# A GpSimd copy into a new SBUF scratch tile after each chunk of four row gathers in the regular layer-2 program

A Trainium2 kernel in raw Bass, reviewed for correctness before it was run.

## The reference

~~~python
import numpy as np
import jax
import jax.numpy as jnp
def _softmax(x, axis=-1):
    return jax.nn.softmax(x, axis=axis)
def _gelu(x):
    return jax.nn.gelu(x, approximate=True)
def _silu(x):
    return jax.nn.silu(x)
def _sigmoid(x):
    return jax.nn.sigmoid(x)
def _layernorm(x, axis=-1, eps=1e-05):
    m = jnp.mean(x, axis=axis, keepdims=True)
    v = jnp.var(x, axis=axis, keepdims=True)
    return (x - m) / jnp.sqrt(v + eps)
def _scatter_add(tgt, idx, src, axis=0):
    return tgt.at[idx].add(src)
def _segment_sum(src, seg, n):
    return jax.ops.segment_sum(src, seg, n)
kernel_name = 'mk_gnn_resnorm_d4_gnn_r8_4e34e4'
def setup_inputs(seed: int=0):
    np.random.seed(seed)
    _w = jnp.asarray
    def _rec_inputs():
        import jax
        import jax.numpy as jnp
        _gk = jax.random.key(seed)
        x = -0.000202 + 1 * jax.random.normal(jax.random.fold_in(_gk, 1), (6250, 128), jnp.float32)
        _s = jax.random.randint(jax.random.fold_in(_gk, 2), (50000,), 0, 6250, jnp.int32)
        _d = jax.random.randint(jax.random.fold_in(_gk, 3), (50000,), 0, 6250, jnp.int32)
        _loop = jnp.arange(6250, dtype=jnp.int32)
        src = jnp.concatenate([_s, _d, _loop])
        dst = jnp.concatenate([_d, _s, _loop])
        _o = jnp.argsort(dst, stable=True)
        src = src[_o]
        dst = dst[_o]
        edge_type_2 = jax.random.randint(jax.random.fold_in(_gk, 13), (106250,), 0, 2, jnp.int32)
        edge_weight = jax.random.uniform(jax.random.fold_in(_gk, 14), (106250,), jnp.float32, 0.0, 1)
        return (x, src, dst, edge_type_2, edge_weight)
    x, src, dst, edge_type_2, edge_weight = _rec_inputs()
    def _L0_gnn_setup():
        import jax, jax.numpy as jnp
        import numpy as np
        N_NODES = 6250
        N_EDGES = 80000
        HIDDEN = 128
        LN_EPS = 1e-05
        key = jax.random.key(seed)
        k_h, k_e, k_w1, k_w2 = jax.random.split(key, 4)
        s = 1.0 / np.sqrt(HIDDEN)
        return {'h': jax.random.normal(k_h, (N_NODES, HIDDEN), dtype=jnp.float32), 'edge_index': jax.random.randint(k_e, (2, N_EDGES), 0, N_NODES, dtype=jnp.int32), 'W1': jax.random.normal(k_w1, (HIDDEN, HIDDEN), dtype=jnp.float32) * s, 'b1': jnp.zeros((HIDDEN,), dtype=jnp.float32), 'W2': jax.random.normal(k_w2, (HIDDEN, HIDDEN), dtype=jnp.float32) * s, 'b2': jnp.zeros((HIDDEN,), dtype=jnp.float32), 'eps': jnp.zeros((), dtype=jnp.float32), 'gamma': jnp.ones((HIDDEN,), dtype=jnp.float32), 'beta': jnp.zeros((HIDDEN,), dtype=jnp.float32)}
    _L0_gnn_all = _L0_gnn_setup()
    _L0_gnn_in = {k: v for k, v in _L0_gnn_all.items() if k in ('W1', 'b1', 'W2', 'b2', 'eps', 'gamma', 'beta')}
    del _L0_gnn_all
    def _L1_gnn_setup():
        import jax, jax.numpy as jnp
        import numpy as np
        N_NODES = 12500
        N_EDGES = 200000
        D_IN, D_HID, D_OUT = (128, 256, 128)
        def _l2norm(v, eps=1e-12):
            n = jnp.linalg.norm(v, axis=-1, keepdims=True)
            return v / jnp.maximum(n, eps)
        def _priv_conv(h, src, dst, n, Wl, bl, Wr, scale):
            xn = _l2norm(h)
            agg = jax.ops.segment_sum(xn[src], dst, num_segments=n)
            h_norm = jnp.linalg.norm(h, axis=-1, keepdims=True)
            out = _l2norm(agg) * h_norm * scale
            out = out @ Wl + bl + h @ Wr
            return _l2norm(out)
        key = jax.random.key(seed)
        ks = jax.random.split(key, 8)
        x = jax.random.normal(ks[0], (N_NODES, D_IN), dtype=jnp.float32)
        edge_index = jax.random.randint(ks[1], (2, N_EDGES), 0, N_NODES, dtype=jnp.int32)
        Wl0 = jax.random.normal(ks[2], (D_IN, D_HID), dtype=jnp.float32) * 0.05
        bl0 = jnp.zeros((D_HID,), dtype=jnp.float32)
        Wr0 = jax.random.normal(ks[3], (D_IN, D_HID), dtype=jnp.float32) * 0.05
        Wl1 = jax.random.normal(ks[4], (D_HID, D_OUT), dtype=jnp.float32) * 0.05
        bl1 = jnp.zeros((D_OUT,), dtype=jnp.float32)
        Wr1 = jax.random.normal(ks[5], (D_HID, D_OUT), dtype=jnp.float32) * 0.05
        scale0 = jnp.ones((), dtype=jnp.float32)
        scale1 = jnp.ones((), dtype=jnp.float32)
        return {'x': x, 'edge_index': edge_index, 'Wl0': Wl0, 'bl0': bl0, 'Wr0': Wr0, 'Wl1': Wl1, 'bl1': bl1, 'Wr1': Wr1, 'scale0': scale0, 'scale1': scale1}
    _L1_gnn_all = _L1_gnn_setup()
    _L1_gnn_in = {k: v for k, v in _L1_gnn_all.items() if k in ('Wl0', 'bl0', 'Wr0', 'Wl1', 'bl1', 'Wr1', 'scale0', 'scale1')}
    del _L1_gnn_all
    def _L2_gnn_setup():
        import jax, jax.numpy as jnp
        import numpy as np
        N_NODES = 6250
        N_EDGES = 100000
        HID = 128
        key = jax.random.key(seed)
        ks = jax.random.split(key, 10)
        s_msg = 1.0 / np.sqrt(2 * HID + 1)
        s_u1 = 1.0 / np.sqrt(2 * HID)
        s_u2 = 1.0 / np.sqrt(HID)
        return {'z': jax.random.normal(ks[0], (N_NODES, HID), dtype=jnp.float32), 'edge_weight': jax.random.uniform(ks[1], (N_EDGES,), dtype=jnp.float32), 'edge_src': jax.random.randint(ks[2], (N_EDGES,), 0, N_NODES), 'edge_dst': jax.random.randint(ks[3], (N_EDGES,), 0, N_NODES), 'Wm': jax.random.normal(ks[4], (2 * HID + 1, HID), dtype=jnp.float32) * s_msg, 'bm': jax.random.normal(ks[5], (HID,), dtype=jnp.float32) * s_msg, 'W1': jax.random.normal(ks[6], (2 * HID, HID), dtype=jnp.float32) * s_u1, 'b1': jax.random.normal(ks[7], (HID,), dtype=jnp.float32) * s_u1, 'W2': jax.random.normal(ks[8], (HID, HID), dtype=jnp.float32) * s_u2, 'b2': jax.random.normal(ks[9], (HID,), dtype=jnp.float32) * s_u2}
    _L2_gnn_all = _L2_gnn_setup()
    _L2_gnn_in = {k: v for k, v in _L2_gnn_all.items() if k in ('Wm', 'bm', 'W1', 'b1', 'W2', 'b2')}
    del _L2_gnn_all
    def _L3_gnn_setup():
        import jax, jax.numpy as jnp
        import numpy as np
        IN_DIM = 128
        OUT_DIM = 128
        N_NODES = 1250
        N_EDGES = 80000
        key = jax.random.key(seed)
        ks = jax.random.split(key, 9)
        X = jax.random.normal(ks[0], (N_NODES, IN_DIM), dtype=jnp.float32)
        edge_index = jax.random.randint(ks[1], (2, N_EDGES), 0, N_NODES, dtype=jnp.int64)
        edge_types = jax.random.randint(ks[2], (N_EDGES,), 0, 2, dtype=jnp.int64)
        s = 1.0 / np.sqrt(IN_DIM)
        W_data = jax.random.uniform(ks[3], (OUT_DIM, IN_DIM), minval=-s, maxval=s, dtype=jnp.float32)
        b_data = jax.random.uniform(ks[4], (OUT_DIM,), minval=-s, maxval=s, dtype=jnp.float32)
        W_control = jax.random.uniform(ks[5], (OUT_DIM, IN_DIM), minval=-s, maxval=s, dtype=jnp.float32)
        b_control = jax.random.uniform(ks[6], (OUT_DIM,), minval=-s, maxval=s, dtype=jnp.float32)
        W_self = jax.random.uniform(ks[7], (OUT_DIM, IN_DIM), minval=-s, maxval=s, dtype=jnp.float32)
        b_self = jax.random.uniform(ks[8], (OUT_DIM,), minval=-s, maxval=s, dtype=jnp.float32)
        return {'X': X, 'edge_index': edge_index, 'edge_types': edge_types, 'W_data': W_data, 'b_data': b_data, 'W_control': W_control, 'b_control': b_control, 'W_self': W_self, 'b_self': b_self}
    _L3_gnn_all = _L3_gnn_setup()
    _L3_gnn_in = {k: v for k, v in _L3_gnn_all.items() if k in ('W_data', 'b_data', 'W_control', 'b_control', 'W_self', 'b_self')}
    del _L3_gnn_all
    return {'x': x, 'src': src, 'dst': dst, 'edge_type_2': edge_type_2, 'edge_weight': edge_weight, 'L0_gnn_W1': _L0_gnn_in['W1'], 'L0_gnn_b1': _L0_gnn_in['b1'], 'L0_gnn_W2': _L0_gnn_in['W2'], 'L0_gnn_b2': _L0_gnn_in['b2'], 'L0_gnn_eps': _L0_gnn_in['eps'], 'L0_gnn_gamma': _L0_gnn_in['gamma'], 'L0_gnn_beta': _L0_gnn_in['beta'], 'L1_gnn_Wl0': _L1_gnn_in['Wl0'], 'L1_gnn_bl0': _L1_gnn_in['bl0'], 'L1_gnn_Wr0': _L1_gnn_in['Wr0'], 'L1_gnn_Wl1': _L1_gnn_in['Wl1'], 'L1_gnn_bl1': _L1_gnn_in['bl1'], 'L1_gnn_Wr1': _L1_gnn_in['Wr1'], 'L1_gnn_scale0': _L1_gnn_in['scale0'], 'L1_gnn_scale1': _L1_gnn_in['scale1'], 'L2_gnn_Wm': _L2_gnn_in['Wm'], 'L2_gnn_bm': _L2_gnn_in['bm'], 'L2_gnn_W1': _L2_gnn_in['W1'], 'L2_gnn_b1': _L2_gnn_in['b1'], 'L2_gnn_W2': _L2_gnn_in['W2'], 'L2_gnn_b2': _L2_gnn_in['b2'], 'L3_gnn_W_data': _L3_gnn_in['W_data'], 'L3_gnn_b_data': _L3_gnn_in['b_data'], 'L3_gnn_W_control': _L3_gnn_in['W_control'], 'L3_gnn_b_control': _L3_gnn_in['b_control'], 'L3_gnn_W_self': _L3_gnn_in['W_self'], 'L3_gnn_b_self': _L3_gnn_in['b_self']}
def reference(x, src, dst, edge_type_2, edge_weight, L0_gnn_W1, L0_gnn_b1, L0_gnn_W2, L0_gnn_b2, L0_gnn_eps, L0_gnn_gamma, L0_gnn_beta, L1_gnn_Wl0, L1_gnn_bl0, L1_gnn_Wr0, L1_gnn_Wl1, L1_gnn_bl1, L1_gnn_Wr1, L1_gnn_scale0, L1_gnn_scale1, L2_gnn_Wm, L2_gnn_bm, L2_gnn_W1, L2_gnn_b1, L2_gnn_W2, L2_gnn_b2, L3_gnn_W_data, L3_gnn_b_data, L3_gnn_W_control, L3_gnn_b_control, L3_gnn_W_self, L3_gnn_b_self):
    import jax
    import jax.numpy as jnp
    def _L0_gnn_ref(h, edge_index, W1, b1, W2, b2, eps, gamma, beta):
        import jax, jax.numpy as jnp
        import numpy as np
        N_NODES = 6250
        N_EDGES = 80000
        HIDDEN = 128
        LN_EPS = 1e-05
        src, dst = (edge_index[0], edge_index[1])
        agg = jax.ops.segment_sum(h[src], dst, num_segments=h.shape[0])
        z = (1.0 + eps) * h + agg
        z = jax.nn.relu(z @ W1.T + b1)
        h_conv = z @ W2.T + b2
        h_res = h_conv + h
        mu = jnp.mean(h_res, axis=-1, keepdims=True)
        var = jnp.var(h_res, axis=-1, keepdims=True)
        h_norm = (h_res - mu) * jax.lax.rsqrt(var + LN_EPS) * gamma + beta
        return jax.nn.relu(h_norm)
    def _L1_gnn_ref(x, edge_index, Wl0, bl0, Wr0, Wl1, bl1, Wr1, scale0, scale1):
        import jax, jax.numpy as jnp
        import numpy as np
        N_NODES = 12500
        N_EDGES = 200000
        D_IN, D_HID, D_OUT = (128, 256, 128)
        def _l2norm(v, eps=1e-12):
            n = jnp.linalg.norm(v, axis=-1, keepdims=True)
            return v / jnp.maximum(n, eps)
        def _priv_conv(h, src, dst, n, Wl, bl, Wr, scale):
            xn = _l2norm(h)
            agg = jax.ops.segment_sum(xn[src], dst, num_segments=n)
            h_norm = jnp.linalg.norm(h, axis=-1, keepdims=True)
            out = _l2norm(agg) * h_norm * scale
            out = out @ Wl + bl + h @ Wr
            return _l2norm(out)
        n = x.shape[0]
        loops = jnp.arange(n, dtype=edge_index.dtype)
        src = jnp.concatenate([edge_index[0], loops])
        dst = jnp.concatenate([edge_index[1], loops])
        h = _priv_conv(x, src, dst, n, Wl0, bl0, Wr0, scale0)
        h = jax.nn.relu(h)
        h = _priv_conv(h, src, dst, n, Wl1, bl1, Wr1, scale1)
        return h
    def _L2_gnn_ref(z, edge_weight, edge_src, edge_dst, Wm, bm, W1, b1, W2, b2):
        import jax, jax.numpy as jnp
        import numpy as np
        N_NODES = 6250
        N_EDGES = 100000
        HID = 128
        n, H = z.shape
        Wd, Ws, ww = (Wm[:H], Wm[H:2 * H], Wm[2 * H])
        msgs = z[edge_dst] @ Wd + z[edge_src] @ Ws + edge_weight[:, None] * ww[None, :] + bm
        agg = jax.ops.segment_max(msgs, edge_dst, num_segments=n)
        deg = jax.ops.segment_sum(jnp.ones_like(edge_weight), edge_dst, num_segments=n)
        agg = jnp.where(deg[:, None] > 0, agg, jnp.zeros((), dtype=z.dtype))
        W1a, W1b = (W1[:H], W1[H:])
        hidden = jax.nn.relu(z @ W1a + agg @ W1b + b1)
        return hidden @ W2 + b2
    def _L3_gnn_ref(X, edge_index, edge_types, W_data, b_data, W_control, b_control, W_self, b_self):
        import jax, jax.numpy as jnp
        import numpy as np
        IN_DIM = 128
        OUT_DIM = 128
        N_NODES = 1250
        N_EDGES = 80000
        src, dst = (edge_index[0], edge_index[1])
        Xs = X[src]
        m_data = Xs @ W_data.T + b_data
        m_ctrl = Xs @ W_control.T + b_control
        msg = jnp.where((edge_types == 0)[:, None], m_data, m_ctrl)
        agg = jax.ops.segment_sum(msg, dst, num_segments=X.shape[0])
        out = agg + (X @ W_self.T + b_self)
        return jax.nn.relu(out)
    edge_index = jnp.stack([src, dst])
    x = _layernorm(x + _L0_gnn_ref(x, edge_index, L0_gnn_W1, L0_gnn_b1, L0_gnn_W2, L0_gnn_b2, L0_gnn_eps, L0_gnn_gamma, L0_gnn_beta), axis=-1)
    x = _layernorm(x + _L1_gnn_ref(x, edge_index, L1_gnn_Wl0, L1_gnn_bl0, L1_gnn_Wr0, L1_gnn_Wl1, L1_gnn_bl1, L1_gnn_Wr1, L1_gnn_scale0, L1_gnn_scale1), axis=-1)
    x = _layernorm(x + _L2_gnn_ref(x, edge_weight, src, dst, L2_gnn_Wm, L2_gnn_bm, L2_gnn_W1, L2_gnn_b1, L2_gnn_W2, L2_gnn_b2), axis=-1)
    x = _layernorm(x + _L3_gnn_ref(x, edge_index, edge_type_2, L3_gnn_W_data, L3_gnn_b_data, L3_gnn_W_control, L3_gnn_b_control, L3_gnn_W_self, L3_gnn_b_self), axis=-1)
    return x
_drawn_inputs = setup_inputs
def setup_inputs(seed=0):
    import zlib
    import numpy as np
    out = dict(_drawn_inputs(seed))
    spreads = {'L0_gnn_b1': (0.0, 0.696),
     'L0_gnn_b2': (0.0, 0.363),
     'L0_gnn_gamma': (1.0, 0.2),
     'L0_gnn_beta': (0.0, 0.1),
     'L1_gnn_bl0': (0.0, 2.0),
     'L1_gnn_bl1': (0.0, 0.1)}
    factors = {'edge_weight': 8.0, 'L1_gnn_Wr0': 24.597, 'L3_gnn_b_self': 3.918, 'L1_gnn_Wl0': 12.572}
    for name, (base, spread) in spreads.items():
        noise = np.random.default_rng([zlib.crc32(name.encode()), seed]).standard_normal(out[name].shape)
        drawn = base * np.exp(spread * noise) if base else spread * noise
        out[name] = jnp.asarray(drawn.astype(out[name].dtype))
    for name, factor in factors.items():
        out[name] = (out[name] * factor).astype(out[name].dtype)
    return out
~~~

## The kernel before

This version passed the check below.

Parts that the change does not touch are left out, as marked.

~~~python
from contextlib import ExitStack
import numpy as np
import concourse.bass as bass
from concourse import mybir
F32 = mybir.dt.float32
BF16 = mybir.dt.bfloat16
I32 = mybir.dt.int32
AX_X = mybir.AxisListType.X
ALU = mybir.AluOpType
ACT = mybir.ActivationFunctionType
P = 128
H = 128
H2 = 256
N = 6250
E = 106250
NT = -(-N // P)
NP = NT * P
N_ET = -(-E // P)
STEPS = N_ET + NT - 1
SC = -(-STEPS // P)
ROWS = SC * P
LAG = NT - 1
RING = 64
SLOT = 264
UP = 136
AHEAD = RING - LAG
REGULAR_RING = 32
GROUPS = (4,) * 11 + (3, 1, 1)
START = [sum(GROUPS[:g]) for g in range(len(GROUPS) + 1)]
NG = len(GROUPS)
GMAX = max(GROUPS)
OH_BATCH = 4
OH_RING = 3 * OH_BATCH
REGS = 8
ADD_LAG = 2
PAIR = 2
NO_NODE = 8192
BIG = 3.3895313892515355e38
LN_EPS = 1e-5
NORM_EPS2 = 1e-24
CH = 4
NCH = -(-N_ET // CH)
TURN, BACK = 2, 3
TURNS_OF_MAX = (2, 6)
MASKS = 3
WINDOW = 64
HOT_RING = 3
END_MARGIN, TILE_MARGIN = 6, 4
DONE_BY = [min(STEPS, -(-START[g + 1] * STEPS // NT) + END_MARGIN) for g in range(NG - 1)] + [STEPS]
NEWEST = [min(s, N_ET - 1, s * N_ET // STEPS + TILE_MARGIN) for s in range(STEPS)]
OLDEST = [max(0, s - (NT - 1), s * N_ET // STEPS - TILE_MARGIN) for s in range(STEPS)]
# ... lines 52 to 56 left out
STAGES = {
# ... lines 58 to 65 left out
LAYERS = tuple(STAGES)
PIECES = ("hi", "rest", "mid", "lo")
REGULAR = {
# ... lines 69 to 75 left out
DENSE = ("l0", "l1a", "l1b", "l3")
POS = 7
HALF = 4 * POS
REC_STEP, REC = 4, 64
WIN_EDGES = REC - REC_STEP + 1
PAIRS = NP // 4
SETS = 2 * -(-PAIRS // P)
TILE_PAIRS = P // 4
HALF_PAIRS = TILE_PAIRS // 2
KEYS = 2 * NT
UNITS = 8
UNITS_AT = ((0, 1), (2,), (3,), (4, 5), (6,), (7,), ())
ONEHOT_RING = 3
QUARTER = HALF_PAIRS // 2
FEW = (1, 4, 7, 10, 13, 16, 18, 21, 24, 27, 30, 33, 36, 38, 41, 44, 46)
MORE = tuple(sorted(FEW + (3, 12, 23, 32, 47)))
MANY = tuple(sorted(MORE + (9, 26, 40)))
GATHERED = {"l0": FEW, "l1a": FEW, "l1b": MANY, "l3": MORE}
COUNTED = tuple(j for j in range(NT) if j not in FEW)
LEFT = tuple(j for j in range(NT) if j not in MANY)
TYPED = tuple(j for j in range(NT) if j not in MORE)
SPAN = 18
SPAN_EDGES = SPAN * P - REC_STEP + 1
SPANS = -(-len(MANY) * SPAN // P)
WSETS = SPANS + SETS
HALF_SETS = WSETS // 2
WINDOW_CHUNKS = ((0, HALF_SETS - SPANS), (HALF_SETS - SPANS, SETS))
TURNS = [(a, min(a + 4, SETS // 2)) for a in range(0, SETS // 2, 4)]
TURN_AT = {4 + 2 * n: (1 + n // 3, n % 3) for n in range(3 * (len(TURNS) - 1))}
WEIGHTS_AT = 12
PLACES_AT = 24
PARKED = 2 + 5
FIRST_BANKS = ((0, 1), (2, 3))
FIRST_SLAB_AT = (150, 156)
FIRST_TYPE_AT = (176, 180)
FIRST_HOT_AT = (194, 198)
SOURCES = ((22, 28), (28, 35), (35, 42), (42, 44)), ((0, 7), (7, 14), (14, 21), (21, 22)), ((44, 47), (47, 48), (48, 49))
PREPARED = ("compared", "tile_index", "mask", "bounds", "step_tile", "bad", "flag", "slots", "bases")
PREPARED_BY_TENSOR = ("counted", "spread", "bad_summed", "slots_turned")
SLOTS = {"l0": 14, "l1a": 14, "l1b": 14, "l3": 14}
BATCH = 6
JUNKS = 3
LEAD, REST = {"l0": 4, "l1a": 2, "l1b": 2, "l3": 7}, 2
TRAIL = {"l0": 14, "l1a": 14, "l1b": 7, "l3": 0}
BEGUN = {"l0": "l1a", "l1a": "l1b"}
STRETCH_US = {"l0": 1.75, "l1a": 1.14, "l1b": 2.58, "l3": 2.28}
STEP_US = {"l0": 0.16, "l1a": 0.16, "l1b": 0.37, "l3": 0.16}
STAGE_US, SINGLE_US = 0.75, 0.55
GROUP_US = {"turn": 1.0, "xturn": 1.0, "hturn": 1.3, "copy": 1.2, "hcopy": 1.6, "first": 2.0, "second": 1.6, "relu": 2.0,
            "bias": 1.6, "squares": 2.2, "squares1": 2.4, "squares2": 2.4, "scale": 1.6, "stats": 2.0, "stats2": 2.0,
            "normalise": 1.8, "normalise2": 1.8, "affine": 2.6, "table": 1.6, "residual": 1.6, "load": 2.0}
FREEING = {"l0": "residual", "l1a": "residual", "l1b": "table", "l3": "residual"}
# ... lines 128 to 243 left out
def l2_slots(regular):
    slots, done = [], 0
    for c in range(NCH + 1):
        places = []
        for most in (1, 1, 1, STEPS) if c < NCH else (STEPS,):
            at, end = done, min(STEPS, done + most)
            while done < end and (NEWEST[done] if regular else min(done, N_ET - 1)) < (c * CH if c < NCH else N_ET):
                done += 1
            places.append(range(at, done))
        slots.append(places)
    return slots
def chunk_tiles(c):
    return range(c * CH, min((c + 1) * CH, N_ET))
class Plan:
    def __init__(self, k, layer, regular):
# ... lines 259 to 281 left out
    def selected(self, g):
        return self.k.sem("l2_selected"), NEWEST[DONE_BY[g] - 1] // CH + 1
    def newest(self, s):
        return NEWEST[s] if self.regular else min(s, N_ET - 1)
# ... lines 286 to 307 left out
SHARED_STORES = {"pieces1": ("pieces", 1), "nodes": ("h1wr1", 1), "l3": ("l2", 1), "l3b": ("pieces", 2)}
OUTPUTS = {"l0": ("l1a",), "l1a": ("l1b", "h1wr1"), "l1b": ("l2",), "l2": ("l3",)}
REGULAR_OUTPUTS = {"l2": ("l3", "l3b"), "l0": ("pieces",), "l1a": ("h1wr1", "pieces1"), "l1b": ("l2", "nodes")}
# ... lines 311 to 319 left out
def tensor_step(k, p, s, cols, n_banks, newest_ready):
    T = k.nc.tensor
# ... lines 322 to 340 left out
def vector_add(k, p, s, cols, n_banks):
    V = k.nc.vector
# ... lines 343 to 357 left out
def gpsimd_gathers(k, p, table, width, start):
    G = k.nc.gpsimd
# ... lines 360 to 369 left out
def turn(k, g, src, width, banks, sem):
    n = 0
    for j in gtiles(g):
        for b in range(width // P):
            t = k.nc.tensor.transpose(k.bank[banks[n // 4]][:, n % 4 * P:(n % 4 + 1) * P],
                                      src(j)[:, b * P:(b + 1) * P], k.IDENT)
            n += 1
    t.then_inc(sem, 1)
# ... lines 378 to 410 left out
def vector_invert(k, p, g, stage):
    V = k.nc.vector
# ... lines 413 to 464 left out
def tensor_l0(k, p):
    T = k.nc.tensor
# ... lines 467 to 543 left out
def scalar_l0(k, p):
    A = k.nc.scalar
# ... lines 546 to 584 left out
def tensor_l1a(k, p):
    T = k.nc.tensor
# ... lines 587 to 611 left out
def vector_l1a(k, p):
    V = k.nc.vector
# ... lines 614 to 663 left out
def scalar_l1a(k, p):
    A = k.nc.scalar
# ... lines 666 to 707 left out
def sync_l1a(k, p):
    S = k.nc.sync
# ... lines 710 to 716 left out
def tensor_l1b(k, p):
    T = k.nc.tensor
# ... lines 719 to 738 left out
def vector_l1b(k, p):
    V = k.nc.vector
# ... lines 741 to 792 left out
def scalar_l1b(k, p):
    A = k.nc.scalar
# ... lines 795 to 828 left out
def sync_l1b(k, p):
    S = k.nc.sync
# ... lines 831 to 879 left out
def vector_typed_one_hots(k, quarter):
    V = k.nc.vector
# ... lines 882 to 894 left out
def load_keys(k, i):
    S = k.nc.sync
# ... lines 897 to 913 left out
def scalar_typed_counts(k, i, u):
    A = k.nc.scalar
# ... lines 916 to 924 left out
def max_tensor_l2(k, p):
    T = k.nc.tensor
# ... lines 927 to 954 left out
    def fold_turn():
        T.transpose(k.bank[max_bank(0)][:, 0:H], k.wms[:, 0, :], k.IDENT).then_inc(k.sem("l2_fold"), 1)
    def fold():
        T.wait_ge(k.sem("l2_folded"), 1)
# ... lines 959 to 961 left out
    def turn_messages(c):
# ... lines 963 to 965 left out
        for q, i in enumerate(tiles):
            T.wait_ge(*p.landed(i))
            T.matmul(bank[:, q * P:(q + 1) * P], k.RG3[:, i % p.ring, UP:UP + H], k.IDENT, is_transpose=True, start=i == tiles[0], stop=False)
        T.wait_ge(k.sem(f"load_mask_{c % MASKS}"), 32 * (c // MASKS + 1))
        T.matmul(bank[:, 0:len(tiles) * P], k.WW9, k.W9[c % MASKS][:, 0:len(tiles) * P], start=False,
                 stop=True).then_inc(k.sem("l2_turned"), 1)
    def turn_back(c):
# ... lines 973 to 975 left out
        for q in range(len(chunk_tiles(c))):
            t = T.transpose(k.bank[BACK][:, q * P:(q + 1) * P], k.SCAN[c % 2][:, q * P:(q + 1) * P], k.IDENT)
        t.then_inc(k.sem("l2_back"), 1)
    def select(c):
# ... lines 980 to 1009 left out
def max_vector_l2(k, p):
# ... lines 1011 to 1046 left out
    def one_hots(c):
# ... lines 1048 to 1050 left out
        V.tensor_tensor(k.HOT[:, c % HOT_RING, 0:n, :], k.IOTA[:, 1:WINDOW + 1].unsqueeze(1).to_broadcast([P, n, WINDOW]),
                        k.LOCEND[:, c * CH:c * CH + n].unsqueeze(2).to_broadcast([P, n, WINDOW]), ALU.is_equal).then_inc(p.hot, 1)
    def take(c):
        V.wait_ge(p.product, c + 1)
# ... lines 1055 to 1081 left out
    one_hots(0)
    fold_turned()
    for c in range(NCH):
        if c + 1 < NCH:
            scan(c + 1)
            one_hots(c + 1)
        if c == 2:
            folded()
        for which in k.slots[c][0:3]:
            nodes(which)
        if typed_unit(c + 2) and c % 2 == 0:
            vector_typed_one_hots(k, (c + 2 + UNITS) // 2)
        if c in FIRST_TYPE_AT:
            vector_first_type(k, Plan(k, "l3", True), 0, FIRST_TYPE_AT.index(c))
        if c in FIRST_HOT_AT:
            vector_rows_hot(k, Plan(k, "l3", True), FIRST_HOT_AT.index(c))
        nodes(k.slots[c][3])
        if c:
            take(c - 1)
    take(NCH - 1)
    nodes(k.slots[NCH][0])
    for stage, g in p.tail:
        node(stage, g)
def max_scalar_l2(k, p):
    A = k.nc.scalar
    def node(stage, g):
        if stage == "relu":
            A.wait_ge(*p.at("first", g))
            if before_group(g) >= 0:
                A.wait_ge(*p.at("lo", before_group(g)))
            relu_bias(k, g, k.b1_2, (max_bank(g),), p.sem(stage))
        elif stage == "deviation":
            A.wait_ge(*p.at("stats", g))
            scalar_deviation(k, p, g, stage)
        elif stage == "normalise":
            A.wait_ge(*p.at("invert", g))
            scalar_normalise(k, p, g, lambda j: k.BEST3[:, j, :], k.xt, stage)
        elif stage == "xcopy":
            A.wait_ge(*p.at("xturn", g))
            copy_aux(k, g, (max_bank(g),), p.sem(stage), k.ROWT3[:, gslice(g), :])
        elif stage in ("hi", "mid"):
            A.wait_ge(*(max_tabled(p, g) if stage == "hi" else p.at("rest", g)))
            if stage == "hi" and before_group(g) >= 0:
                A.wait_ge(*p.stored("l3", before_group(g)))
                A.wait_ge(*p.stored("l3b", before_group(g)))
            at = H * (stage == "mid")
            for rows, pieces in message_pieces(k, g):
                t = A.copy(pieces[:, :, at:at + H], rows)
            t.then_inc(p.sem(stage), 1)
    def nodes(which):
        for s in which:
            if s in p.due:
                node(*p.due[s])
    for c in range(NCH):
        for which in k.slots[c][0:3]:
            nodes(which)
        n, slot = len(chunk_tiles(c)), c * CH % p.ring
        A.wait_ge(k.sem("l2_back"), c + 1)
        if c * CH >= p.ring:
            A.wait_ge(p.product, c - p.ring // CH + 1)
        A.copy(k.RG3[:, slot:slot + n, 0:H], wide(k.bank[BACK][:, 0:n * P], P)).then_inc(k.sem("l2_back_copied"), 1)
        if typed_unit(c):
            scalar_typed_counts(k, *typed_unit(c))
        nodes(k.slots[c][3])
    nodes(k.slots[NCH][0])
    for stage, g in p.tail:
        node(stage, g)
        if stage == "lo":
            store_messages(k, p, g, A)
def max_gpsimd_l2(k, p):
    G = k.nc.gpsimd
    for i in range(N_ET):
        if i >= AHEAD and i % CH == 0:
            G.wait_ge(k.sem("l2_turned"), (i - AHEAD) // CH + 1)
        gather(k, p, i, k.tab["l2"], H, UP)
def max_sync_l2(k, p):
    S = k.nc.sync
    def nodes(which):
        for s in which:
            if s in p.due:
                node(*p.due[s])
    def node(stage, g):
        if stage == "lo":
            store_messages(k, p, g, S)
    def load_mask(c):
        if c >= MASKS:
            S.wait_ge(k.sem("l2_scanned"), c - MASKS + 1)
        S.dma_start(k.MASK3[c % MASKS], k.mask_dram[0:1, c * 512:(c + 1) * 512].to_broadcast([P, 512])).then_inc(
            k.sem(f"load_mask_{c % MASKS}"), 16)
        m = len(chunk_tiles(c)) * P
        S.dma_start(k.W9[c % MASKS][:, 0:m], k.weight_parts_dram[:, c * CH * P:c * CH * P + m]).then_inc(
            k.sem(f"load_mask_{c % MASKS}"), 16)
    def store_typed(i):
        S.wait_ge(k.sem("typed_units"), UNITS * (i + 1))
        S.dma_start(k.typed_dram[i], k.TSLAB[i % 2].rearrange("p s d -> p (s d)")).then_inc(typed_slab_stored(k, i)[0], 16)
    def typed_end(c):
        if typed_unit(c - 2) and typed_unit(c - 2)[1] == UNITS - 1:
            store_typed(typed_unit(c - 2)[0])
            load_keys(k, typed_unit(c - 2)[0] + 2)
    def first_slab(h):
        messages_stored(k, p, 24)
        S.wait_ge(*typed_slab_stored(k, 0))
        load_typed_slab(k, Plan(k, "l3", True), 0, h)
    for c in range(MASKS):
        load_mask(c)
    S.dma_start(k.SRCG[:], k.span3_dram).then_inc(k.sem("load_nodes"), 16)
    for c in range(NCH):
        if c == 2:
            store_typed(0)
            load_keys(k, 2)
        typed_end(c)
        if c + MASKS < NCH:
            load_mask(c + MASKS)
        for which in k.slots[c]:
            nodes(which)
        if c in FIRST_SLAB_AT:
            first_slab(FIRST_SLAB_AT.index(c))
    nodes(k.slots[NCH][0])
    typed_end(NCH)
    typed_end(NCH + 1)
    for i in (len(TYPED) - 2, len(TYPED) - 1):
        S.wait_ge(*typed_slab_stored(k, i))
    for a, b in SOURCES[0]:
        load_messages(k, p, a, b)
    S.wait_ge(p.product, NCH)
    for a, b in SOURCES[1]:
        load_messages(k, p, a, b)
    messages_stored(k, p, 43)
    load_typed_slab(k, Plan(k, "l3", True), 1, 0)
    for a, b in SOURCES[2]:
        load_messages(k, p, a, b)
    load_typed_slab(k, Plan(k, "l3", True), 1, 1)
def tensor_l2(k, p):
    T = k.nc.tensor
    def node(stage, g):
        if stage == "turn":
            T.wait_ge(*p.at("present", g))
            turn(k, g, k.acc(H), H, low(g), p.sem(stage))
        elif stage == "first":
            T.wait_ge(*p.at("copy", g))
            for b, q, n in parts(g, 4):
                o = k.bank[high(g)[b]][:, 0:n * P]
                T.matmul(o, k.w1_2[:, 0, :], k.AUX3[:, START[g] + q:START[g] + q + n, :], start=True, stop=False)
                t = T.matmul(o, k.w1_2[:, 1, :], region(k.ZT, g, P)[:, q * P:(q + n) * P], start=False, stop=True)
            t.then_inc(p.sem(stage), 1)
        elif stage == "second":
            T.wait_ge(*p.at("relu", g))
            products(k, g, lambda q: blocks(k.HT, g, q), [k.w2_2[:]], H, low(g), p.sem(stage))
        elif stage == "xturn":
            T.wait_ge(*p.at("normalise", g))
            turn(k, g, k.xt, H, high(g), p.sem(stage))
# ... lines 1233 to 1236 left out
    def newest_ready(s):
        if s == 0 or p.newest(s) // CH != p.newest(s - 1) // CH:
            T.wait_ge(k.sem("l2_back_copied"), p.newest(s) // CH + 1)
    def steps(which):
        for s in which:
# ... lines 1242 to 1244 left out
    def turn_messages(c):
# ... lines 1246 to 1249 left out
        for q, i in enumerate(tiles):
            t = T.transpose(k.bank[TURN][:, q * P:(q + 1) * P], k.RG3[:, i % p.ring, UP:UP + H], k.IDENT)
        t.then_inc(k.sem("l2_turned"), 1)
    turn_messages(0)
    T.wait_ge(k.sem("l2_acc_set"), 1)
    for c in range(NCH):
# ... lines 1256 to 1263 left out
        for q in range(len(chunk_tiles(c))):
            t = T.transpose(k.bank[BACK][:, q * P:(q + 1) * P], k.SCAN[c % 2][:, q * P:(q + 1) * P], k.IDENT)
        t.then_inc(k.sem("l2_back"), 1)
        steps(k.slots[c][3])
# ... lines 1268 to 1270 left out
def vector_l2(k, p):
# ... lines 1272 to 1315 left out
    V.memset(k.RG3[:, 0:p.ring, H:H + 1], 1.0).then_inc(k.sem("l2_acc_set"), 1)
    for i in range(2 * CH):
        message(i)
    V.wait_ge(k.sem("l2_acc_set"), 1)
    for c in range(NCH):
# ... lines 1321 to 1327 left out
        V.tensor_tensor_scan(k.SCAN[c % 2][:, 0:n], k.MASK[:, c % 2, 0:n], k.bank[TURN][:, 0:n],
                             k.SCAN[(c - 1) % 2][:, 511:512] if c else -BIG, ALU.min,
                             ALU.max).then_inc(k.sem("l2_scanned"), 1)
        message((c + 2) * CH)
        steps(k.slots[c][0])
        message((c + 2) * CH + 1)
        steps(k.slots[c][1])
        message((c + 2) * CH + 2)
        steps(k.slots[c][2])
        message((c + 2) * CH + 3)
        steps(k.slots[c][3])
    steps(k.slots[NCH][0])
# ... lines 1340 to 1343 left out
def scalar_l2(k, p):
    A = k.nc.scalar
# ... lines 1346 to 1368 left out
    for c in range(NCH):
        steps(k.slots[c][0])
        steps(k.slots[c][1])
        steps(k.slots[c][2])
        n, slot = len(chunk_tiles(c)), c * CH % p.ring
        A.wait_ge(k.sem("l2_back"), c + 1)
        if c * CH >= p.ring:
            A.wait_ge(p.product, p.last_step_of(chunk_tiles(c)[-1] - p.ring) + 1)
        A.copy(k.RG3[:, slot:slot + n, 0:H], wide(k.bank[BACK][:, 0:n * P], P)).then_inc(k.sem("l2_back_copied"), 1)
# ... lines 1378 to 1381 left out
def gpsimd_l2(k, p):
    G = k.nc.gpsimd
    for i in range(N_ET):
        if i >= AHEAD:
            G.wait_ge(k.sem("l2_message"), i - AHEAD + 1)
        if i >= RING and i % CH == 0:
            G.wait_ge(k.sem("l2_turned"), (i - RING) // CH + 1)
        gather(k, p, i, k.tab["l2"], H, UP)
def sync_l2(k, p):
    S = k.nc.sync
# ... lines 1392 to 1417 left out
def tensor_l3(k, p):
    T = k.nc.tensor
# ... lines 1420 to 1425 left out
def vector_l3(k, p):
    V = k.nc.vector
# ... lines 1428 to 1456 left out
def scalar_l3(k, p):
    A = k.nc.scalar
# ... lines 1459 to 1472 left out
def sync_l3(k, p):
    S = k.nc.sync
# ... lines 1475 to 1483 left out
LAYER_PROGRAMS = {
# ... lines 1485 to 1490 left out
PIECE_CHUNKS = [(t, min(t + 4, NT)) for t in range(0, NT, 4)]
EARLY_PIECES = 7
def tensor_spans(k):
    T = k.nc.tensor
    T.wait_ge(k.sem("span_copied"), 1)
    for c in range(SPANS):
        T.transpose(k.bank[0][:, c * P:(c + 1) * P], k.SPAN_TO[:, c * P:(c + 1) * P], k.IDENT)
        t = T.transpose(k.bank[1][:, c * P:(c + 1) * P], k.SPAN_FROM[:, c * P:(c + 1) * P], k.IDENT)
    t.then_inc(k.sem("span_turned"), 1)
def tensor_turn_table(k, n, which, bank):
# ... lines 1501 to 1571 left out
N_SUMS = 2
ROW_BANKS = {"l0": (6,), "l1a": (2, 3), "l1b": (2, 3), "l3": (2, 3)}
TYPED_BANKS = (5, 7)
# ... lines 1575 to 1747 left out
def dense_vector_l0(k, p):
# ... lines 1749 to 1827 left out
    V.wait_ge(k.sem("prep_numbers"), 1)
    V.tensor_scalar(k.IDB1024, k.IDENT, 1024.0, None, ALU.mult)
    V.tensor_scalar(k.IDB128, k.IDENT, float(P), None, ALU.mult)
    vector_spans(k)
    vector_pieces(k, range(0, EARLY_PIECES))
# ... lines 1833 to 1857 left out
def dense_scalar_l0(k, p):
    A = k.nc.scalar
# ... lines 1860 to 1932 left out
def dense_gpsimd_l0(k, p):
    G = k.nc.gpsimd
# ... lines 1935 to 1937 left out
def dense_sync_l0(k, p):
    S = k.nc.sync
# ... lines 1940 to 2093 left out
def dense_scalar_l1a(k, p):
    A = k.nc.scalar
# ... lines 2096 to 2157 left out
STORE_LAG = 4
# ... lines 2159 to 2206 left out
def dense_tensor_l1b(k, p):
    T = k.nc.tensor
# ... lines 2209 to 2305 left out
def dense_scalar_l1b(k, p):
    A = k.nc.scalar
# ... lines 2308 to 2427 left out
def dense_tensor_l3(k, p):
    T = k.nc.tensor
# ... lines 2430 to 2486 left out
def dense_scalar_l3(k, p):
    A = k.nc.scalar
# ... lines 2489 to 2506 left out
def dense_sync_l3(k, p):
    S = k.nc.sync
# ... lines 2509 to 2533 left out
DENSE_PROGRAMS = {
# ... lines 2535 to 2539 left out
REGULAR_PROGRAMS = {**DENSE_PROGRAMS, "l2": (max_tensor_l2, max_vector_l2, max_scalar_l2, max_gpsimd_l2, max_sync_l2)}
def prep_gpsimd(k, a):
    G = k.nc.gpsimd
    G.wait_ge(k.load_dst.sem, k.load_dst.n)
    G.tensor_copy(k.IDB, k.IDENT)
    G.tensor_copy(k.IOTAB, k.IOTA)
    G.tensor_scalar(k.IOTAB1, k.IOTA, float(P), None, ALU.add).then_inc(k.sem("prep_numbers"), 1)
# ... lines 2547 to 2559 left out
def prep_tensor(k, a):
    T = k.nc.tensor
# ... lines 2562 to 2585 left out
def prep_vector(k, a):
# ... lines 2587 to 2657 left out
    BKI, BP, BPI = col(11).bitcast(I32), col(2802), col(2801).bitcast(I32)
    FLI, CEI = col(15).bitcast(I32), col(2800).bitcast(I32)
# ... lines 2660 to 2673 left out
    ROWB, ROWF, ROWC = col(3000, 2 * P), col(3300, 2 * P), col(3600, 2 * P)
# ... lines 2675 to 2678 left out
    NOTEMPTY, NSTEP, TEND, DIFF = col(3900, NT), col(3960, NT), col(2930, NT), col(4080, NT)
    ONEROW, OVER = col(4140, NT), col(5240, NT)
# ... lines 2681 to 2691 left out
    JS, IS, JC, ISUM = col(4200, SC), col(4210, SC), k.JC, col(4240, SC)
    for c in range(SC):
        GE = col(4300 + 64 * c, NT)
# ... lines 2695 to 2702 left out
    ISF = col(5300, SC)
# ... lines 2704 to 2710 left out
    OFF, LATE = col(5350, 2 * SC), col(2860, NT)
# ... lines 2712 to 2727 left out
def prep_sync(k, a):
    S = k.nc.sync
# ... lines 2730 to 2767 left out
def places_gpsimd(k):
    G = k.nc.gpsimd
# ... lines 2770 to 2775 left out
def places_tensor(k):
    T = k.nc.tensor
    T.wait_ge(*k.prepared("slots"))
    T.transpose(k.bank[7][0:SC, 2 * P:3 * P], k.SLF[:, 0:SC], k.IDENT)
    T.transpose(k.bank[7][0:SC, 3 * P:4 * P], k.SLF[:, SC:2 * SC], k.IDENT).then_inc(k.prepared("slots_turned")[0], 1)
    T.wait_ge(k.sem("prep_places"), 1)
    for n, v in enumerate((k.LC, k.LE)):
        for h in range(2):
            c0, c1 = (0, 4) if h == 0 else (4, SC)
            for c in range(c0, c1):
                t = T.transpose(k.bank[2 * n + h][:, (c - c0) * P:(c - c0 + 1) * P], v[:, c * P:(c + 1) * P], k.IDENT)
            t.then_inc(k.sem("prep_places_turned"), 1)
def places_vector(k):
# ... lines 2789 to 2791 left out
    SLI = k.col(5320, SC).bitcast(I32)
    V.tensor_scalar(SLI, k.ISI, RING - 1, None, ALU.bitwise_and).then_inc(o.sem, o.up())
    settled()
    V.tensor_scalar(k.SLF[:, 0:SC], SLI, float(SLOT), None, ALU.mult)
    V.tensor_copy(k.SLF[:, SC:2 * SC], k.JC).then_inc(k.prepared("slots")[0], 1)
    V.wait_ge(*k.prepared("slots_turned"))
    V.tensor_copy(k.BROW2, k.bank[7][0:SC, 2 * P:4 * P]).then_inc(k.prepared("bases")[0], 1)
    V.wait_ge(k.load_src.sem, k.load_src.n)
    V.scalar_tensor_tensor(k.SRC3, k.SRC[:], 2.0, k.TYPE, ALU.mult, ALU.add).then_inc(k.sem("prep_src3"), 1)
    V.wait_ge(k.sem("gather_step_rows"), 16 * 2 * SC)
    V.tensor_tensor(k.NE, k.DCUR, k.DNXT, ALU.not_equal)
    for c in range(SC):
        t = V.tensor_scalar(k.LC[:, c * P:(c + 1) * P], k.DCUR[:, c * P:(c + 1) * P], k.SUB[:, c:c + 1], -1.0, ALU.subtract, ALU.add)
    t.then_inc(o.sem, o.up())
    settled()
    V.scalar_tensor_tensor(k.LE, k.LC, 1.0, k.NE, ALU.add, ALU.mult).then_inc(o.sem, o.up())
    settled()
    V.tensor_scalar(k.LE, k.LE, -1.0, None, ALU.add).then_inc(k.sem("prep_places"), 1)
    V.wait_ge(k.sem("win_rows_0"), 16 * WINDOW_CHUNKS[0][1])
    for n, dst in enumerate((k.LOC, k.LOCEND)):
        for h in range(2):
            c0, c1 = (0, 4) if h == 0 else (4, SC)
            V.wait_ge(k.sem("prep_places_turned"), 2 * n + h + 1)
            V.tensor_copy(dst[:, c0 * P:c1 * P], k.bank[2 * n + h][:, 0:(c1 - c0) * P]).then_inc(k.sem("prep_tables"), 1)
def places_sync(k):
    S = k.nc.sync
    S.wait_ge(*k.prepared("bases"))
    for dst, src in ((k.SRC, k.src_cols), (k.TYPE, k.type_cols), (k.WEIGHT, k.weight_cols), *k.late_weights):
        S.dma_start(dst, src).then_inc(k.load_src.sem, 16)
        k.load_src.n += 16
    S.wait_ge(k.sem("win_rows_0"), 16 * WINDOW_CHUNKS[0][1])
    for n in range(2):
        S.dma_start(k.BASES[n:n + 1, :], k.BROW2[:, n * P:(n + 1) * P]).then_inc(k.sem("move_bases"), 16)
    S.wait_ge(k.sem("prep_src3"), 1)
    S.dma_start(k.src3_dram, k.SRC3).then_inc(k.sem("store_src3"), 16)
SRC_A, SRC_B, SLAB = NT * 384, 4 * NT * 64, NT * 64
PARK = SRC_A + SRC_B + 2 * 4 * H2
ARENA = PARK + 3 * ROWS + 512
RING_WORDS = 14 * 192
def after_preparation(k, e):
    e.wait_ge(k.sem("prep_tables"), 4)
    e.wait_ge(k.sem("move_bases"), 32)
    e.wait_ge(k.sem("store_src3"), 16)
    e.wait_ge(k.sem("store_mask"), 16)
    e.wait_ge(k.load_src.sem, k.load_src.n)
    e.wait_ge(k.sem("span_rows"), 16 * SPANS)
    e.wait_ge(k.sem("win_rows_1"), 16 * (WINDOW_CHUNKS[1][1] - WINDOW_CHUNKS[1][0]))
def build(nc, a, out):
    ctx = ExitStack()
    with ctx:
        k = Kit()
        k.nc, k.out = nc, out
        named, scope = {}, [ctx]
        def sem(name):
            if name not in named:
                named[name] = scope[-1].enter_context(nc.semaphore(name))
            return named[name]
        def prepared(what):
            if what in PREPARED:
                return sem("prepared"), PREPARED.index(what) + 1
            return sem("prepared_by_tensor"), PREPARED_BY_TENSOR.index(what) + 1
        def sb(name, shape, dt=F32):
            return ctx.enter_context(nc.sbuf_tensor(name, shape, dt))
        def dram(name, shape, dt=F32):
            return nc.dram_tensor(name, shape, dt, kind="Internal").ap()
        k.sem = sem
        k.prepared = prepared
        k.X = sb("x_nodes", [P, NT, H])
        k.ARENA = sb("arena", [P, ARENA])
        k.RING = sb("ring_of_rows", [P, RING_WORDS])
        k.SRC, k.WEIGHT = k.RING[:, 0:N_ET].bitcast(I32), k.RING[:, N_ET:2 * N_ET]
        k.SCAN = [k.RING[:, 2 * N_ET + n * 512:2 * N_ET + (n + 1) * 512] for n in range(2)]
        k.SRCG, k.DLG = sb("span_sources", [P, len(MANY) * SPAN], I32), sb("span_targets", [P, len(MANY) * SPAN, 2], BF16)
        k.CST = sb("consts", [P, 3 * P + 3 * SC + 1 + NT + 2 * WSETS])
        k.ZT = sb("zt", [P, GMAX * H2])
        k.HT = sb("ht", [P, GMAX * H2])
        k.JUNK = sb("junk", [P, JUNKS, H2], BF16)
        k.FLAG = sb("irregular", [1, 1], I32)
        k.IDB, k.IOTAB, k.IOTAB1 = (sb(n, [P, P], BF16)[:] for n in ("identity_bf16", "iota_bf16", "second_iota_bf16"))
        k.one_eps = sb("one_plus_eps", [P, 1])
        k.ST = sb("bn_parts", [P, GMAX, 6])
        k.MV = sb("mean_var", [P, NT, 2])
        k.RSTD = sb("rstd", [P, NT])
        k.NMR = sb("neg_mean_rstd", [P, NT])
        k.SS = sb("sumsq", [P, 3, NT])
        k.NRM = sb("norms", [P, 3, NT])
        k.RN = sb("rnorms", [P, 3, NT])
        k.HN = sb("h_norm", [P, 2, NT])
        k.ones, k.eps_col = sb("ones", [P, 1]), sb("ln_eps", [P, 1])
        k.FIRSTW, k.BAD = sb("row_firsts", [P, SC]), sb("irregularities", [P, 7])[:]
        k.CHUNKS, k.SPREAD = sb("chunk_firsts", [P, 4], I32)[:], sb("chunk_spreads", [P, 2])[:]
        k.WCNT, k.WSTI = k.JUNK.rearrange("p q c -> p (q c)").bitcast(F32)[:, 0:WSETS], k.JUNK.rearrange("p q c -> p (q c)").bitcast(I32)[:, P:P + WSETS]
        at = lambda a, n: k.ARENA[:, a:a + n]
        k.ACC, k.RG = at(0, NT * SLOT), at(NT * SLOT, RING * SLOT)
        k.OH = at(NT * SLOT + RING * SLOT, OH_RING * P).rearrange("p (s e) -> p s e", e=P)
        park = at(PARK, 2 * ROWS + ROWS + 512)
        k.BEST, k.ROWT3 = at(0, NP + WINDOW), wide(at(NP + WINDOW, NP), H)
        k.BEST3 = wide(k.BEST[:, 0:NP], H)
        hot = at(NT * SLOT + RING * SLOT, HOT_RING * CH * WINDOW + 4 * 192)
        k.HOT = hot[:, 0:HOT_RING * CH * WINDOW].rearrange("p (s q e) -> p s q e", q=CH, e=WINDOW)
        k.PIECES0, k.LAST_PIECES = hot[:, HOT_RING * CH * WINDOW:], at(2 * NP + WINDOW, 192)
        k.LOC, k.LOCEND = park[:, 0:ROWS], park[:, ROWS:2 * ROWS]
        k.DST, k.NEXT = (k.RING[:, n * N_ET:(n + 1) * N_ET].bitcast(I32) for n in (1, 2))
        k.WITHIN, k.CHANGE = k.DST.bitcast(F32), k.NEXT.bitcast(F32)
        k.FIRST = park[:, 3 * ROWS + 512 - N_ET:].bitcast(I32)
        k.BASES = park[0:2, 2 * ROWS:3 * ROWS].bitcast(I32)
        k.MASK = park[:, 3 * ROWS:].bitcast(BF16).rearrange("p (n e) -> p n e", e=512)
        k.MASK3 = [k.MASK[:, 0, :], k.MASK[:, 1, :], at(SRC_A + SRC_B + 3 * H2, H2).bitcast(BF16)]
        sa = at(0, SRC_A)
        sb_ = at(SRC_A, SRC_B)
        slab_at = lambda v, a: v[:, a:a + SLAB].bitcast(BF16).rearrange("p (s d) -> p s d", d=P)
        k.XP0 = sa[:, 0:NT * 192].bitcast(BF16).rearrange("p (t k c) -> p t k c", k=3, c=H)
        k.XB = sb_[:, 0:NT * 192].bitcast(BF16).rearrange("p (t k c) -> p t k c", k=3, c=H)
        k.XP1 = sa.bitcast(BF16).rearrange("p (t k c) -> p t k c", k=3, c=H2)
        k.H1 = wide(sa, 384)[:, :, 0:H2]
        k.GB = at(SRC_A + SRC_B, 2 * 4 * H2).rearrange("p (n t c) -> p n t c", n=2, c=H2)
        k.R1 = [at(SRC_A + SRC_B + n * 512, 512).rearrange("p (t c) -> p t c", c=H) for n in range(3)]
        k.slabs = {"l0": [slab_at(sa, NT * 192 + n * SLAB) for n in range(2)],
                   "l1a": [slab_at(sb_, NT * 192), slab_at(park, 0)],
                   "l1b": [slab_at(sb_, NT * 192), slab_at(sb_, 0)]}
        rows_at = lambda v, words: [v[:, n * words:(n + 1) * words].bitcast(BF16) for n in range(v.shape[1] // words)]
        k.rows = {"l0": rows_at(k.RING, 192), "l1a": rows_at(k.RING, 192), "l1b": rows_at(sb_[:, SLAB:SLAB + 14 * 384], 384),
                  "l3": rows_at(k.RING, 192)}
        one_hots_at = lambda v, a: v[:, a:a + BATCH * P].bitcast(BF16).rearrange("p (c v) -> p c v", v=P)
        k.OHG = {"l0": one_hots_at(park, ONEHOT_RING * KEYS * 8), "l1a": one_hots_at(sa, 384 * START[NG - 2]),
                 "l1b": one_hots_at(park, 0), "l3": one_hots_at(park, 0)}
        typed = at((NT + REGULAR_RING) * SLOT, (RING - REGULAR_RING) * SLOT)
        k.TSLAB = [slab_at(typed, n * SLAB) for n in range(2)]
        halves = lambda at0, n: typed[:, 2 * SLAB + at0:2 * SLAB + at0 + n // 2].bitcast(BF16).rearrange("p (c v) -> p c v", c=QUARTER)
        k.TKEY, k.TSRC = ([halves(n * QUARTER * (KEYS + P) // 2 + at0, m) for n in range(2)]
                          for at0, m in ((0, QUARTER * KEYS), (QUARTER * KEYS // 2, QUARTER * P)))
        keys = typed[:, 2 * SLAB + QUARTER * (KEYS + P):]
        k.KEYS = [keys[:, n * 2 * TILE_PAIRS:(n + 1) * 2 * TILE_PAIRS].bitcast(BF16) for n in range(2)]
        k.slabs["l3"], k.slabs1 = ([slab_at(sa, at0 + n * SLAB) for n in range(2)] for at0 in (0, NP + WINDOW))
        k.YP = wide(at(NT * SLOT, NT * 384).bitcast(BF16), 768)
        k.GB3 = park[:, BATCH * P:BATCH * P + 2 * GMAX * H].rearrange("p (n t c) -> p n t c", n=2, c=H)
        tables = sa[:, NT * 192 + 2 * SLAB:]
        k.KT, k.ST16 = (tables[:, n * PAIRS:(n + 1) * PAIRS].bitcast(BF16).rearrange("p (c d) -> p c d", d=2)
                        for n in range(2))
        k.KEY = [park[:, n * KEYS * 8:(n + 1) * KEYS * 8].bitcast(BF16).rearrange("p (c v) -> p c v", c=HALF_PAIRS)
                 for n in range(ONEHOT_RING)]
        k.OHS = [sb_[:, NT * 192 + n * P * 8:NT * 192 + (n + 1) * P * 8].bitcast(BF16).rearrange(
            "p (c v) -> p c v", c=HALF_PAIRS) for n in range(ONEHOT_RING)]
        k.count_banks = ((2, 3), (5, 7))
        half = HALF_SETS * P // 2
        k.CMPW = [sb_[:, n * half:(n + 1) * half].bitcast(BF16) for n in range(SC)]
        k.THR16 = sb_[:, SC * half:(SC + 2) * half].bitcast(mybir.dt.int16)
        k.LTW = sb_[:, (SC + 2) * half:(SC + 3) * half].bitcast(BF16)
        k.STEPUP = sb_[:, 9600:9600 + SC * (P + 1) // 2 + 1].bitcast(BF16)[:, 0:SC * (P + 1)].rearrange("p (c e) -> p c e", e=P + 1)
        k.NOTHING = sb_[:, 10060:10061].bitcast(BF16)[:, 0:1]
        k.RECT = sb_[:, 10996:10996 + SPANS * 4 * REC].bitcast(I32).rearrange("p (s e) -> p s e", e=4 * REC)
        k.RECW = [at(a, (last - first) * P).bitcast(I32).rearrange("p (s e) -> p s e", e=P)
                  for a, (first, last) in zip((PARK, NT * 192 + SLAB), WINDOW_CHUNKS)]
        k.WKEY, k.WFAR, k.WTYP, k.WSRC = (sb_[:, n * SETS * 32:(n + 1) * SETS * 32].bitcast(BF16).rearrange(
# ... lines 2946 to 2953 left out
        k.IDB128, k.IDB1024 = many[:, 0:P], many[:, P:2 * P]
        k.IDENT, k.SHIFT2, k.IOTA = k.CST[:, 0:P], k.CST[:, 0:2 * P], k.CST[:, 2 * P:3 * P]
        k.STEPNO, k.BOUND = k.CST[:, 3 * P:3 * P + SC], k.CST[:, 3 * P + SC:3 * P + SC + 1]
        k.AT_MOST = k.CST[:, 3 * P + SC + 1:3 * P + 2 * SC + 1]
# ... lines 2958 to 2964 left out
        k.PS = ctx.enter_context(nc.psum_tensor("banks", [P, 8, 512], F32))
# ... lines 2966 to 2972 left out
        k.row3 = lambda j: k.rows3(group_of(j))[:, j - START[group_of(j)], :]
        k.w1t0, k.w2t0, k.b1_0 = sb("l0_w1t", [P, H]), sb("l0_w2t", [P, H]), sb("l0_b1", [P, 1])
        k.b2_0, k.gam, k.bet = sb("l0_b2", [P, H]), sb("l0_gamma", [P, H]), sb("l0_beta", [P, H])
        k.scal = sb("scalars", [P, 3])
        k.wl0, k.wr0, k.bl0, k.bl1 = sb("l1_wl0", [P, H2]), sb("l1_wr0", [P, H2]), sb("l1_bl0", [P, H2]), sb("l1_bl1", [P, H])
        k.wl1, k.wr1 = sb("l1_wl1", [P, 2, H]), sb("l1_wr1", [P, 2, H])
        k.wms, k.bm = sb("l2_wm", [P, 2, H]), sb("l2_bm", [P, H])
        k.b1_2, k.bm_col = sb("l2_b1", [P, 1]), sb("l2_bm_column", [P, 1])
        k.FOLD = k.HT[:, 0:H]
        gap = [at(SRC_A + SRC_B + H2, 2 * H2), at(SRC_A + SRC_B + 4 * H2, 4 * H2)]
# ... lines 2983 to 3090 left out
def kernel(**k):
# ... lines 3092 to 3099 left out
    edge_cols = lambda v: padded(v, N_ET * P, NO_NODE).reshape(N_ET, P).T
    chunk_ends = [padded(v, 2 * P, N).reshape(2, P).T for v in (dst[::CH * P], dst[CH * P::CH * P])]
    consts = np.zeros((P, 3 * P + 3 * SC + 1 + NT + 2 * WSETS), np.float32)
    consts[:, 0:P] = np.eye(P)
# ... lines 3104 to 3123 left out
    arrays = {
        "x": padded(k["x"], NP, 0), "src_cols": tiles(src), "type_cols": tiles(k["edge_type_2"]),
        "dst_rows": edge_rows(dst), "next_rows": edge_rows(dst[1:]), "dst_cols": edge_cols(dst), "next_cols": edge_cols(dst[1:]),
        "chunk_firsts": np.concatenate(chunk_ends, axis=1), "chunk_row": np.repeat(dst[::CH * P], CH)[None, 0:N_ET],
        "chunk_bases": dst[::CH * P][None, :],
        "prev_rows": edge_rows(np.concatenate([np.full(1, NO_NODE, dst.dtype), dst])),
        "row_before": edge_rows(np.concatenate([np.zeros(P, dst.dtype), dst])),
# ... lines 3131 to 3147 left out
    a = {n: nc.dram_tensor(f"in_{n}", v.shape, mybir.dt.from_np(v.dtype), kind="ExternalInput").ap() for n, v in arrays.items()}
    out = nc.dram_tensor("out", (N, H), F32, kind="ExternalOutput").ap()
# ... lines 3150 to 3152 left out
~~~

## The change

The regular layer-2 program has GpSimd issue 831 row gathers, four to a chunk, kept ahead of the TensorEngine by the count of turned chunks. The change puts one small GpSimd instruction after each full chunk: a copy of the 128x128 identity into a dedicated scratch tile, `k.BETWEEN`. This separates the gather bursts with compute on the issuing engine. The layer's data path, semaphores and results stay as they were.

~~~diff
--- before.py
+++ after.py
@@ -1153,8 +1153,10 @@
     for i in range(N_ET):
         if i >= AHEAD and i % CH == 0:
             G.wait_ge(k.sem("l2_turned"), (i - AHEAD) // CH + 1)
         gather(k, p, i, k.tab["l2"], H, UP)
+        if i % CH == CH - 1:
+            G.tensor_copy(k.BETWEEN, k.IDENT)
 def max_sync_l2(k, p):
     S = k.nc.sync
     def nodes(which):
         for s in which:
@@ -2866,8 +2868,9 @@
         k.ZT = sb("zt", [P, GMAX * H2])
         k.HT = sb("ht", [P, GMAX * H2])
         k.JUNK = sb("junk", [P, JUNKS, H2], BF16)
         k.FLAG = sb("irregular", [1, 1], I32)
+        k.BETWEEN = sb("between_chunks", [P, P])[:]
         k.IDB, k.IOTAB, k.IOTAB1 = (sb(n, [P, P], BF16)[:] for n in ("identity_bf16", "iota_bf16", "second_iota_bf16"))
         k.one_eps = sb("one_plus_eps", [P, 1])
         k.ST = sb("bn_parts", [P, GMAX, 6])
         k.MV = sb("mean_var", [P, NT, 2])
~~~

## The check

The check is the build for the chip, then a run in the instruction-level simulator with its race detector on. The run must end, and the outputs must be finite and agree with the reference within bounds. The ways it can end:

A. it passes
B. a data race: two accesses to the same memory (SBUF, PSUM or DRAM) that nothing orders, a PSUM bank conflict among them
C. a semaphore race: a wait that different increments can meet, or an increment or clear that is not ordered with a wait and can change what the wait sees
D. deadlock or hang: instructions wait on each other for ever, whether the build finds the cycle, the simulator stops, or the run times out
E. NaN or inf turns up in an output or on the way
F. wrong values: finite, but they differ from the reference by more than the check allows
G. a read of memory that was never written or still holds another tile's data, or an access out of bounds
H. the build refuses the kernel: no space, an operand or instruction that the hardware rules do not allow, or a check of the builder such as low-precision accumulation
I. the chip stops the program with an error

## The review, before the run

Sizes: `N_ET` = 831, `CH` = 4, `NCH` = 208, `AHEAD` = 64 - 48 = 16. The copy runs when `i % CH == CH - 1`, so at i = 3, 7, ..., 827. That is 207 copies; the last three gathers have none after them.

**SBUF space (least trusted).** `sb("between_chunks", [P, P])` adds 128 fp32 words, 512 bytes, per partition.
- The Trainium skill's SBUF page leaves about 208 KiB per partition, or 53,248 words.
- The big visible tensors are `ARENA` 36,608, `X` 6,272, `RING` 2,688, `ZT` and `HT` 2,048, the two span tables 900, `CST` 515, `JUNK` 384 and the bf16 constants 192.
- Statistics and small columns take about 780 words, and the visible weights about 2,440.
- The sum is about 52,830 words, or about 52,950 if each tensor is rounded up to 32 bytes. With the new tile it is about 53,080.
- This fits by some 170 words, provided the omitted lines allocate little. Views such as `gap = [at(...)]` and `k.FOLD = k.HT[:, 0:H]` suggest that later weights live inside existing tensors. The margin is thin and not proven.

**Write after write on `k.BETWEEN`.** Copy n+1 overwrites copy n, with four gathers between them and no semaphore for the copy.
- Both run on GpSimd, with the same shape and partitions. Each Q7 core rewrites only its own 16 partitions, in its own order.
- The skill's GPSIMD page warns of a Pool instruction that reads what another core wrote. Nothing reads `BETWEEN`, so that case does not arise.
- A detector that demands a wait for same-engine overwrites would report this place. The three-deep `JUNK` scratch, beside groups of up to four tiles, suggests such overwrites are already tolerated, but its uses are omitted.

**Read of `k.IDENT`.** It is `k.CST[:, 0:P]`, a separate tensor that holds loaded constants. `prep_gpsimd` waits with `G.wait_ge(k.load_dst.sem, k.load_dst.n)` and then reads the same view in `G.tensor_copy(k.IDB, k.IDENT)`. The load is therefore already ordered before GpSimd. Concurrent reads by transposes are harmless, and no visible line writes the view later.

**Gather ring.** The copy touches neither `RG3` nor any ring slot. Each gather is still issued after the same `l2_turned` wait, and its landing semaphore is still reached through `gather`. The copy needs no gathered data, so a DMA in flight beside it is harmless.

**Semaphore counts.** The copy has no `then_inc`, so no count changes. The last wait on `l2_turned` is at i = 828, for (828 - 16)//4 + 1 = 204, and 208 increments are made.

**Deadlock.** The copy waits on no semaphore. It follows the fourth gather of its chunk in program order, so it cannot hold back a gather that this chunk's turn requires. Later gathers are only delayed by a finite amount. The TensorEngine still gets tiles up to 16 ahead of the gate.

**Hardware rules.** Both operands are SBUF, fp32, [128, 128], start at partition 0 and are element aligned. GpSimd touches no PSUM. The shared SBUF port pair with VectorE can cost time; exclusive locking blocks one side and does not change values.

**Uninitialised reads and numerics.** `BETWEEN` is write-only and reaches no output. The identity is finite, and no arithmetic in the layer changes.

**Scope.** `k.BETWEEN` is assigned in `build` beside the other `sb` tensors, under a name no visible allocation uses. It does not alias the arena.

Every ordering suspicion closes, apart from how the detector treats an overwrite by the same engine. SBUF capacity remains, and the visible sum favours a fit.

Chances: A 0.76, B 0.08, C 0.01, D 0.02, E 0.005, F 0.01, G 0.01, H 0.10, I 0.005.

Forecast: A.

## The result

The version failed with a data race.

~~~text
RaceCondition: Single-core race (core 0)
WRITE(between_chunks) without proper synchronization with prior op WRITE(between_chunks) which is Pool instruction #1106, but this WRITE is only synchronized with Pool instructions through #8.
Prior Instruction I-37836 :  PL TensorCopy out=[dt.float32@between_chunks_set:[[128, 128], [1, 128]]] in=[dt.float32@consts_set:[[515, 128], [1, 128]]] 
Current Instruction I-37849 :  PL TensorCopy out=[dt.float32@between_chunks_set:[[128, 128], [1, 128]]] in=[dt.float32@consts_set:[[515, 128], [1, 128]]] 
~~~

## The repair

A later version passed the same check. Against the failing version:

~~~diff
--- before.py
+++ after.py
@@ -1149,19 +1149,19 @@
         if stage == "lo":
             store_messages(k, p, g, A)
 def max_gpsimd_l2(k, p):
     G = k.nc.gpsimd
     for i in range(N_ET):
         if i >= AHEAD and i % CH == 0:
             G.wait_ge(k.sem("l2_turned"), (i - AHEAD) // CH + 1)
         gather(k, p, i, k.tab["l2"], H, UP)
         if i % CH == CH - 1:
-            G.tensor_copy(k.BETWEEN, k.IDENT)
+            G.nop(cycle_cnt=700)
 def max_sync_l2(k, p):
     S = k.nc.sync
     def nodes(which):
         for s in which:
             if s in p.due:
                 node(*p.due[s])
     def node(stage, g):
         if stage == "lo":
             store_messages(k, p, g, S)
@@ -2863,19 +2863,18 @@
         k.RING = sb("ring_of_rows", [P, RING_WORDS])
         k.SRC, k.WEIGHT = k.RING[:, 0:N_ET].bitcast(I32), k.RING[:, N_ET:2 * N_ET]
         k.SCAN = [k.RING[:, 2 * N_ET + n * 512:2 * N_ET + (n + 1) * 512] for n in range(2)]
         k.SRCG, k.DLG = sb("span_sources", [P, len(MANY) * SPAN], I32), sb("span_targets", [P, len(MANY) * SPAN, 2], BF16)
         k.CST = sb("consts", [P, 3 * P + 3 * SC + 1 + NT + 2 * WSETS])
         k.ZT = sb("zt", [P, GMAX * H2])
         k.HT = sb("ht", [P, GMAX * H2])
         k.JUNK = sb("junk", [P, JUNKS, H2], BF16)
         k.FLAG = sb("irregular", [1, 1], I32)
-        k.BETWEEN = sb("between_chunks", [P, P])[:]
         k.IDB, k.IOTAB, k.IOTAB1 = (sb(n, [P, P], BF16)[:] for n in ("identity_bf16", "iota_bf16", "second_iota_bf16"))
         k.one_eps = sb("one_plus_eps", [P, 1])
         k.ST = sb("bn_parts", [P, GMAX, 6])
         k.MV = sb("mean_var", [P, NT, 2])
         k.RSTD = sb("rstd", [P, NT])
         k.NMR = sb("neg_mean_rstd", [P, NT])
         k.SS = sb("sumsq", [P, 3, NT])
         k.NRM = sb("norms", [P, 3, NT])
         k.RN = sb("rnorms", [P, 3, NT])
~~~

## Which parts matter

Each of these was run through the same check:

- only the part of the repair at lines 1158 to 1158 (from `G.tensor_copy(k.BETWEEN, k.IDENT)`) of the failing version: passed the check

## Why

The fault is the added pair of lines in `max_gpsimd_l2`:

`if i % CH == CH - 1:`
`G.tensor_copy(k.BETWEEN, k.IDENT)`

With `N_ET` = 831 and `CH` = 4, the copy is issued 207 times. Every copy writes the same 128x128 fp32 tile, `between_chunks`. There is one such tile and it is not rotated.

No copy carries a `then_inc`, so no semaphore records directly that one has finished, and no instruction can wait on the copy itself. The next copy comes four gathers later on the same engine, and no printed wait names the earlier copy.

The only wait printed in the loop is `G.wait_ge(k.sem("l2_turned"), (i - AHEAD) // CH + 1)`. With `AHEAD` = 16 it first runs at i = 16, after the copies at i = 3, 7, 11 and 15. Those four have no printed wait between them. From i = 16 on, the wait observes an increment by the TensorEngine on a matmul that follows the landing of gathers. It does not observe a GpSimd copy.

The tool says this directly. The write "is only synchronized with Pool instructions through #8", while the prior write is "Pool instruction #1106". Both named instructions are `PL TensorCopy` from `consts_set` into `between_chunks_set`, so the conflict is write after write on one engine. The detector does not take program order on GpSimd as ordering the two writes. Which two trips the message names cannot be counted out from the printed code.

The repair has two parts. `G.nop(cycle_cnt=700)` replaces the copy and so removes the only write to the tile. The run with only that line changed passed with `k.BETWEEN` still allocated, so that line is the whole cure. It does more than quiet the check: no conflicting access is left. Dropping the `sb("between_chunks", [P, P])` line removes a tile that no longer has a user. It has nothing to do with the race, and SBUF space was not the problem.

The nop keeps a pause between chunks. By the Trainium skill's page "Advanced Engine Details and Errata", a NOP counts sequencer cycles, and the Pool sequencer runs at 1.2 GHz, so 700 cycles are about 583 ns.

If the copy itself were wanted, each one could increment one semaphore kept for the copies, and GpSimd could wait for the previous count before the next copy. That is not run.

The evidence does not settle whether a wait from i = 16 on would have ordered some later pair indirectly. It also does not settle whether the failing version's outputs would have been right, since the run stopped at the race.

## On a chip

Most likely only the checker objects: the Trainium skill's page "GPSIMD Engine Reference" says each Q7 core serves its own 16 partitions and starts the next instruction after finishing its share. The code writes the same identity values each time, and nothing printed reads `k.BETWEEN`. No chip run is shown.

## The review in hindsight

The review found the exact place, "Copy n+1 overwrites copy n, with four gathers between them and no semaphore for the copy", and wrote that a detector demanding a wait "would report this place". It then gave B 0.08 and chose A.

The step that went wrong is "The three-deep `JUNK` scratch ... suggests such overwrites are already tolerated". This was inferred from a buffer depth, and the review itself noted that the uses of `JUNK` are omitted.

Printed code pointed the other way. `places_vector` writes `k.LE` with `.then_inc(o.sem, o.up())`, calls `settled()`, and only then rewrites it on the same engine with `V.tensor_scalar(k.LE, k.LE, ...)`. `vector_l2` ends a `memset` with `.then_inc(k.sem("l2_acc_set"), 1)` and later waits on that semaphore itself. The first also involves a read, and the accesses that the second wait guards are not printed, so they are not a pure match, but they show the kernel waiting on its own engine's semaphores at these places.

The Q7 argument, "in its own order", concerns values on a chip, while the check includes a race detector. "The copy has no `then_inc`, so no count changes" is right about the counts, but the missing `then_inc` also means that no semaphore directly records the end of a copy.

Capacity was named as least trusted. The tile fits: the run that kept it passed.

## What to carry to other kernels

When an instruction is added inside a loop, treat its destination as a buffer like any other, even if it is scratch that nothing reads. Ask which semaphore shows the previous trip's write finished; with no `then_inc` on the write, look for a later increment on the same engine that covers it and that is waited on. The printed loop shows none, and this race detector rejected the unsynchronised write after write on the same engine. If only a delay is wanted, use an instruction with no memory operand: replacing the copy with `G.nop(cycle_cnt=700)` passed here. Such a nop does not show that earlier work has finished, so it does not replace a wait.
